# A change to a kernel

A Trainium2 kernel in raw Bass. Each change is traced through the code before it is run; then its result is given, and at the end why.

## The inputs

The reference program's inputs, by name, type and shape:

~~~text
L0_attn_x: float32 [16, 512, 128]
L0_attn_Wq: float32 [128, 512]
L0_attn_Wk: float32 [128, 512]
L0_attn_Wv: float32 [128, 512]
L0_attn_Wo: float32 [512, 128]
L0_ffn_w1_w: float32 [512, 128]
L0_ffn_w1_s: float32 [512]
L0_ffn_w2_w: float32 [512, 128]
L0_ffn_w2_s: float32 [512]
L0_ffn_h1_w: float32 [512, 512]
L0_ffn_h1_s: float32 [512]
L0_ffn_h2_w: float32 [512, 512]
L0_ffn_h2_s: float32 [512]
L0_ffn_w3_w: float32 [128, 512]
L0_ffn_w3_s: float32 [128]
~~~

## The kernel

This version passes the check below.

~~~python
from contextlib import ExitStack
import numpy as np
import concourse.bass as bass
from concourse import mybir
B, T, D = 16, 512, 128
H, DK = 16, 32
HID = 512
DECAY = 0.99
EPS = 1e-5
P = 128
NG = H // 4
NC = T // P
ITEMS = NG * NC
NU = NG * (NC - 1)
NM = HID // P
F32 = mybir.dt.float32
F32R = mybir.dt.float32r
ALU = mybir.AluOpType
ACT = mybir.ActivationFunctionType
NEWTON = 1
ROOT_STEPS = 2 + 5 * NEWTON
LOAD, LN1, XT, PROJ = -16, -15, -10, -8
LOAD_RES, WO, LN2A, LN2B, XT2, W12, H1, H2, W3, LN3 = 8, 19, 20, 21, 22, 23, 25, 29, 33, 34
FIRST_LOOPED, END_LOOPED = 3, B - 1
FIRST, END = -1, B + 2
def fills(slot):
    out = []
    for kind, off in (("w3", W3), ("wo", WO), ("xt2", XT2), ("xt", XT)):
        if off % ITEMS == slot:
            out.append((kind, 0, off))
    for kind, off in (("h1", H1), ("h2", H2)):
        for m in range(NM):
            if (off + m) % ITEMS == slot:
                out.append((kind, m, off + m))
    for m in range(NM):
        if (W12 + m // 2) % ITEMS == slot:
            out += [("gate", m, W12 + m // 2), ("up", m, W12 + m // 2)]
    for g in range(NG):
        off = PROJ + 4 * g
        for n, use in enumerate([("left", 2 * g), ("left", 2 * g + 1), ("kv", 2 * g), ("kv", 2 * g + 1)]):
            if (off + n // 2) % ITEMS == slot:
                out.append((*use, off + n // 2))
    return out
def mid_fills(slot):
    return fills(slot)[:(len(fills(slot)) + 1) // 2]
def end_fills(slot):
    return fills(slot)[(len(fills(slot)) + 1) // 2:]
RING = [(s, *use) for s in range(ITEMS) for use in fills(s)]
assert len(RING) % 2 == 0
def constants():
    k = DECAY ** -np.arange(T, dtype=np.float64)
    r, t = np.arange(P)[:, None], np.arange(P)[None, :]
    tri = (r <= t).astype(np.float64)
    p_mask = np.stack([tri / k[c * P:(c + 1) * P][None, :] for c in range(NC)], 1)
    d_mask = tri * (DECAY ** (t - r).astype(np.float64) - 1.0)
    quad = np.arange(P) // DK
    right_scale = np.where((quad % 2 == 1)[:, None], k[None, :], 1.0)
    tok_kappa = k.reshape(NC, P).T
    eps_t = EPS * k.reshape(NC, P).T ** 4
    sk = np.zeros((P, 2, 2, DK))
    e = np.zeros((P, 2, DK))
    for row in range(P):
        h, part = quad[row] // 2, quad[row] % 2
        sk[row, h] = 1.0 if part == 0 else 0.0
        if part:
            sk[row, h, 0] = -1.0
        e[row, h] = 1.0
    out = {"c_tri": tri, "c_pmask": p_mask.reshape(P, NC * P), "c_dmask": d_mask,
           "c_rscale": right_scale, "c_kappa": tok_kappa, "c_eps": eps_t,
           "c_kappa1": np.stack([tok_kappa, np.ones((P, NC))], 2).reshape(P, -1),
           "c_small": np.tile(np.repeat([-0.5, 1.5, EPS, 1.0], NC), (P, 1)),
           "c_sk": sk.reshape(P, -1), "c_e": e.reshape(P, -1), "c_id": np.eye(P)}
    return {n: np.ascontiguousarray(a.astype(np.float32)) for n, a in out.items()}
def build(nc, x, w_left, w_kv, w_o, w_1, w_2, h_1, h_2, w_3, f_1, f_2, f_h1, f_h2, f_3, tables, out):
    with ExitStack() as ctx:
        def sb(name, shape, dt=F32):
            return ctx.enter_context(nc.sbuf_tensor(name, shape, dt))
        def bank(name):
            return ctx.enter_context(nc.psum_tensor(name, [P, 512], F32))
        def sem(name):
            return ctx.enter_context(nc.semaphore(name))
        def halves(name, n):
            return sb(name + "_hi", [P, n], F32R), sb(name + "_lo", [P, n], F32R)
        wl, wkv = halves("wl", 8 * P), halves("wkv", 2 * 512)
        w1, w2 = halves("w1", HID), halves("w2", HID)
        wh1, wh2 = halves("wh1", NM * HID), halves("wh2", NM * HID)
        wo = sb("wo", [P, NG, D])
        w3 = sb("w3", [P, NM, D])
        sc1, sc2, sch1, sch2 = (sb(n, [P, NM]) for n in ("sc1", "sc2", "sch1", "sch2"))
        tri, dmask = sb("tri", [P, P]), sb("dmask", [P, P])
        pmask = sb("pmask", [P, NC, P])
        rscale = sb("rscale", [P, T])
        kappa, eps_t = sb("kappa", [P, NC]), sb("eps_t", [P, NC])
        kappa1 = sb("kappa1", [P, NC, 2])
        skmask = sb("skmask", [P, 2, 2 * DK])
        emask = sb("emask", [P, 2, DK])
        ident = sb("ident", [P, P])
        small, held = sb("small", [P, 4, NC]), sb("held", [P, 1])
        xin, x2 = sb("xin", [P, NC, D]), sb("x2", [P, NC, D])
        xn2 = sb("xn2", [P, NC, D])
        stats, mv = sb("stats", [P, 4, NC, 6]), sb("mv", [P, 4, NC, 2])
        rstd, newton = sb("rstd", [P, 4, NC]), sb("newton", [P, 4, NC])
        xt, xt2 = halves("xt", T), halves("xt2", T)
        left, right = sb("left", [P, NG, 2, T]), sb("right", [P, NG, 2, T])
        kn, vn = sb("kn", [P, NG, NC, P]), sb("vn", [P, NG, NC, P])
        kk = sb("kk", [P, 2, 4, 2, DK])
        pm, dm, wt = sb("pm", [P, 2, 4, P]), sb("dm", [P, 2, 4, P]), sb("wt", [P, 2, 4, P])
        skbd = sb("skbd", [P, 2, 2, 2 * DK])
        ebd = sb("ebd", [P, 2, 2, DK])
        qpn = sb("qpn", [P, 2, 2, P])
        ot = sb("ot", [P, NG, T])
        silu = sb("silu", [P, HID])
        pre = sb("pre", [P, 2, T])
        hid, gel = halves("hid", NM * T), halves("gel", NM * T)
        gel2 = sb("gel2", [P, NM, T])
        outt = gel2[:, 0, :].rearrange("p (c d) -> p c d", c=NC)
        ps_aw = ctx.enter_context(nc.psum_tensor("ps_aw", [P, 2, 512], F32))
        ps_x, ps_o = bank("ps_x"), bank("ps_o")
        ps_sk, ps_e = bank("ps_sk"), bank("ps_e")
        ps_f = [bank("ps_f0"), bank("ps_f1")]
        aw_v = ps_aw[:].rearrange("p k (w r t) -> p w r k t", w=2, r=2)
        a_v, w_v = aw_v[:, 0], aw_v[:, 1]
        x_v = ps_x[:, 0:2 * P].rearrange("p (r t) -> p r t", r=2)
        t_v = ps_o[:, P:3 * P].rearrange("p (r t) -> p r t", r=2)
        sk_v = ps_sk[:, 0:4 * DK].rearrange("p (r f) -> p r f", r=2)
        e_v = ps_e[:, 0:2 * DK].rearrange("p (r f) -> p r f", r=2)
        f_v = [b[:].rearrange("p (c d) -> p c d", c=4) for b in ps_f]
        s_const, s_hi, s_split, s_w3s = sem("const_loaded"), sem("weights_hi"), sem("weights_split"), sem("w3_scaled")
        s_x, s_xr, s_out = sem("x_loaded"), sem("xres_loaded"), sem("out_stored")
        s_ln = [sem(f"ln{i}_step") for i in range(4)]
        s_xt, s_xhi, s_xlo = sem("xt_ready"), sem("xt_hi"), sem("xt_lo")
        s_xt2, s_x2hi, s_x2lo = sem("xt2_ready"), sem("xt2_hi"), sem("xt2_lo")
        s_left, s_kv = sem("left_ready"), sem("kv_ready")
        s_leftc, s_rightc, s_kn, s_vn = sem("left_copied"), sem("right_copied"), sem("k_copied"), sem("v_copied")
        s_kk = sem("kappa_k")
        s_a, s_m = sem("scores_ready"), sem("scores_masked")
        s_xr_, s_p, s_d = sem("pd_ready"), sem("p_copied"), sem("d_copied")
        s_sk, s_skbd = sem("sk_ready"), sem("sk_spread")
        s_t, s_qpn = sem("qp_turned"), sem("qp_copied")
        s_w, s_wt = sem("weights_ready"), sem("weights_masked")
        s_o, s_ot = sem("o_ready"), sem("o_copied")
        s_e, s_ebd = sem("e_ready"), sem("e_spread")
        s_y, s_x2 = sem("y_ready"), sem("x2_added")
        s_gate, s_up, s_silu, s_h = sem("gate_ready"), sem("up_ready"), sem("silu_done"), sem("h_done")
        s_hhi, s_hlo = sem("pre_hi"), sem("pre_lo")
        s_h1, s_g1, s_h2, s_g2 = sem("h1_ready"), sem("gelu1_done"), sem("h2_ready"), sem("gelu2_done")
        s_w3, s_fin = sem("w3_ready"), sem("out_added")
        s_q = sem("q_copied")
        s_yc, s_w3c = sem("y_copied"), sem("w3_copied")
        s_root = [sem(f"ln{i}_root_step") for i in range(4)]
        def count(bb, per, index):
            return bb * per + (index + 1)
        def due(n):
            return not isinstance(n, int) or n > 0
        def has(it, off):
            return not isinstance(it, int) or 0 <= it - off // ITEMS < B
        def batch(it, off):
            return it - off // ITEMS
        def items(it, slot, lag):
            j = slot - lag
            bb = it if j >= 0 else it - 1
            if isinstance(bb, int) and not 0 <= bb < B:
                return None
            j %= ITEMS
            return bb, j, j // NC, j % NC
        def runs(eng, body):
            for it in range(FIRST, FIRST_LOOPED):
                body(it)
            with eng.Fori(FIRST_LOOPED, END_LOOPED) as it:
                body(it)
            for it in range(END_LOOPED, END):
                body(it)
        def freed_by(kind, n):
            return {
                "xt": [(s_xhi, 1, 0), (s_xlo, 1, 0)],
                "xt2": [(s_x2hi, 1, 0), (s_x2lo, 1, 0)],
                "left": [(s_leftc, 8, n)],
                "kv": [(s_kn, 8, n), (s_vn, 8, n)],
                "wo": [(s_yc, 1, 0)], "w3": [(s_w3c, 1, 0)],
                "gate": [(s_silu, 4, n)], "up": [(s_h, 4, n)],
                "h1": [(s_g1, 4, n)], "h2": [(s_g2, 4, n)],
            }[kind]
        def ring_place(kind, n):
            return next(i for i, u in enumerate(RING) if u[1:3] == (kind, n))
        def fill_bank(kind, n):
            return ring_place(kind, n) % 2
        def wait_bank_free(pe, it, kind, n):
            i = ring_place(kind, n)
            for back in range(2, 3 * len(RING), 2):
                turn, at = divmod(i - back, len(RING))
                _, pkind, pn, poff = RING[at]
                pit = it + turn
                if isinstance(pit, int) and not 0 <= pit - poff // ITEMS < B:
                    if pit < FIRST:
                        return
                    continue
                for s, per, index in freed_by(pkind, pn):
                    pe.wait_ge(s, count(batch(pit, poff), per, index))
                return
        NCONST = 11 + 4 + 3
        block = ctx.enter_context(nc.Block())
        def flat(tile):
            return tile.rearrange("p a b -> p (a b)")
        ffn_stage = [gel2[:, i, :] for i in range(NM)] + [ot[:, i, :] for i in range(NG)] + [pre[:, i, :] for i in range(2)]
        parts = [(w_1, w1), (w_2, w2)] + [(src[:, k * HID:(k + 1) * HID], [x_[:, k * HID:(k + 1) * HID] for x_ in pair])
                                          for src, pair in ((h_1, wh1), (h_2, wh2)) for k in range(NM)]
        raw = [(w_left, flat(left[:, 2]), wl), (w_kv, flat(left[:, 3]), wkv)] + [
            (src, stage, pair) for (src, pair), stage in zip(parts, ffn_stage)]
        raw3 = right[:, 3, 0, :].rearrange("p (m d) -> p m d", m=NM)
        row3 = right[:, 3, 1, 0:D]
        NRAW = len(raw)
        s_raw = [sem(f"raw_weights{n}_loaded") for n in range(NRAW)]
        @block.sync
        def _(sp):
            consts = [(tri[:], "c_tri"), (dmask[:], "c_dmask"), (pmask[:].rearrange("p c t -> p (c t)"), "c_pmask"),
                      (rscale[:], "c_rscale"), (kappa[:], "c_kappa"), (eps_t[:], "c_eps"),
                      (skmask[:].rearrange("p a b -> p (a b)"), "c_sk"), (emask[:].rearrange("p a b -> p (a b)"), "c_e"),
                      (ident[:], "c_id"), (small[:].rearrange("p a b -> p (a b)"), "c_small"),
                      (kappa1[:].rearrange("p a b -> p (a b)"), "c_kappa1")]
            def load(it):
                if has(it, LOAD):
                    bb = batch(it, LOAD)
                    if due(seen := count(bb, 1, -1)):
                        sp.wait_ge(s_xt, seen)
                    sp.dma_start(xin[:], x[bb].rearrange("(c p) d -> p c d", p=P)).then_inc(s_x, 16)
            def body(it):
                for slot in range(ITEMS):
                    if slot == LOAD % ITEMS and it is not FIRST:
                        load(it)
                    if slot == LOAD_RES % ITEMS and has(it, LOAD_RES):
                        bb = batch(it, LOAD_RES)
                        if due(seen := count(bb, 1, -1)):
                            sp.wait_ge(s_xt2, seen)
                        sp.dma_start(xn2[:], x[bb].rearrange("(c p) d -> p c d", p=P)).then_inc(s_xr, 16)
                    if slot == LN3 % ITEMS and has(it, LN3):
                        bb = batch(it, LN3)
                        sp.wait_ge(s_fin, count(bb, 1, 0))
                        sp.dma_start(out[bb].rearrange("(c p) d -> p c d", p=P), outt).then_inc(s_out, 16)
            load(FIRST)
            for n, (src, stage, _) in enumerate(raw[:2]):
                sp.dma_start(stage, src).then_inc(s_raw[n], 16)
            for n, (dst, name) in enumerate(consts):
                sp.dma_start(dst, tables[name]).then_inc(s_const, 16)
            for dst, src in ((sc1, f_1), (sc2, f_2), (sch1, f_h1), (sch2, f_h2)):
                sp.dma_start(dst[:], src).then_inc(s_const, 16)
            sp.dma_start(wo[:], w_o.rearrange("(g p) d -> p g d", p=P)).then_inc(s_const, 16)
            sp.dma_start(raw3, w_3.rearrange("(m p) d -> p m d", p=P)).then_inc(s_const, 16)
            sp.dma_start(row3, f_3).then_inc(s_const, 16)
            for n, (src, stage, _) in enumerate(raw[2:], 2):
                sp.dma_start(stage, src).then_inc(s_raw[n], 16)
            runs(sp, body)
            sp.wait_ge(s_out, 16 * B)
        @block.tensor
        def _(pe):
            mm = nc.tensor.matmul
            def three(dst, lo_hi_l, lo_hi_r, start=True, stop=True):
                (lh, ll), (rh, rl) = lo_hi_l, lo_hi_r
                mm(dst, ll, rh, start=start, stop=False)
                mm(dst, lh, rl, start=False, stop=False)
                return mm(dst, lh, rh, start=False, stop=stop)
            def scores(bb, j, g, c):
                n = count(bb, ITEMS, j)
                if c == 0:
                    pe.wait_ge(s_leftc, count(bb, 8, 2 * g + 1))
                    pe.wait_ge(s_rightc, count(bb, 8, 2 * g + 1))
                if due(seen := n - 1):
                    pe.wait_ge(s_m, seen)
                if due(seen := n - 3):
                    pe.wait_ge(s_wt, seen)
                for h in range(4):
                    r, q = h // 2, 64 * (h % 2) + DK
                    m = mm(a_v[:, r, h % 2, :], left[q:q + DK, g, r, c * P:(c + 1) * P],
                           right[q:q + DK, g, r, c * P:(c + 1) * P], start=True, stop=True)
                m.then_inc(s_a, 1)
            def pd(bb, j, g, c):
                n, b2 = count(bb, ITEMS, j), j % 2
                if c == 0:
                    pe.wait_ge(s_kn, count(bb, 8, 2 * g + 1))
                else:
                    if due(seen := count(bb, NU, 3 * g + c - 1)):
                        pe.wait_ge(s_skbd, seen)
                pe.wait_ge(s_m, n)
                if due(seen := n - 1):
                    pe.wait_ge(s_p, seen)
                if due(seen := n - 1):
                    pe.wait_ge(s_d, seen)
                for r in range(2):
                    if c:
                        mm(x_v[:, r, :], skbd[:, r].rearrange("p a b -> p (a b)"), right[:, g, r, c * P:(c + 1) * P],
                           start=True, stop=False, skip_group_check=True)
                    for part, src in ((0, dm), (1, pm)):
                        for hh in range(2):
                            q, h = 64 * hh + DK * part, 2 * r + hh
                            m = mm(x_v[q:q + DK, r, :], kn[:, g, c, h * DK:(h + 1) * DK], src[:, b2, h, :],
                                   start=(c == 0), stop=True, skip_group_check=True)
                m.then_inc(s_xr_, 1)
            def update_sk(bb, j, g, c):
                u = 3 * g + c
                pe.wait_ge(s_kk, count(bb, NU, u))
                if due(seen := count(bb, NU, u - 1)):
                    pe.wait_ge(s_skbd, seen)
                for r in range(2):
                    for hh in range(2):
                        h, q = 2 * r + hh, 64 * hh
                        kh = kn[:, g, c, h * DK:(h + 1) * DK]
                        mm(sk_v[q:q + DK, r, :], kh, kk[:, u % 2, h].rearrange("p a b -> p (a b)"),
                           start=(c == 0 and r == 0), stop=True, skip_group_check=True)
                        m = mm(sk_v[q + DK:q + 2 * DK, r, 0:DK], kh, kh, start=(c == 0 and r == 0), stop=True,
                               skip_group_check=True)
                m.then_inc(s_sk, 1)
            def turn_qp(bb, j, g, c):
                u = 3 * g + c
                pe.wait_ge(s_p, count(bb, ITEMS, j))
                if due(seen := count(bb, NU, u - 1)):
                    pe.wait_ge(s_qpn, seen)
                if due(seen := count(bb, ITEMS, j) - 2):
                    pe.wait_ge(s_ot, seen)
                for r in range(2):
                    m = nc.tensor.transpose(t_v[:, r, :], left[:, g, r, c * P:(c + 1) * P], ident[:])
                m.then_inc(s_t, 1)
            def weights(bb, j, g, c, newest):
                n = count(bb, ITEMS, j)
                if newest:
                    pe.wait_ge(s_m, count(newest[0], ITEMS, newest[1]))
                pe.wait_ge(s_p, n)
                pe.wait_ge(s_d, n)
                if due(seen := n - 1):
                    pe.wait_ge(s_wt, seen)
                for h in range(4):
                    r, q = h // 2, 64 * (h % 2)
                    m = mm(w_v[:, r, h % 2, :], left[q:q + 64, g, r, c * P:(c + 1) * P],
                           right[q:q + 64, g, r, c * P:(c + 1) * P], start=True, stop=True)
                m.then_inc(s_w, 1)
            def outputs(bb, j, g, c):
                n, b2 = count(bb, ITEMS, j), j % 2
                if c == 0:
                    pe.wait_ge(s_vn, count(bb, 8, 2 * g + 1))
                else:
                    if due(seen := count(bb, NU, 3 * g + c - 1)):
                        pe.wait_ge(s_ebd, seen)
                pe.wait_ge(s_wt, n)
                if due(seen := n - 1):
                    pe.wait_ge(s_ot, seen)
                if c:
                    for r in range(2):
                        mm(ps_o[64 * r:64 * r + 64, 0:P], ebd[:, r].rearrange("p a b -> p (a b)"),
                           right[:, g, r, c * P:(c + 1) * P], start=True, stop=False, skip_group_check=True)
                for h in range(4):
                    m = mm(ps_o[DK * h:DK * h + DK, 0:P], vn[:, g, c, h * DK:(h + 1) * DK], wt[:, b2, h, :],
                           start=(c == 0), stop=True, skip_group_check=True)
                m.then_inc(s_o, 1)
            def update_e(bb, j, g, c):
                u = 3 * g + c
                pe.wait_ge(s_qpn, count(bb, NU, u))
                if due(seen := count(bb, NU, u - 1)):
                    pe.wait_ge(s_ebd, seen)
                for r in range(2):
                    for hh in range(2):
                        h = 2 * r + hh
                        m = mm(e_v[64 * hh:64 * hh + 64, r, :], qpn[:, u % 2, r, 64 * hh:64 * hh + 64],
                               vn[:, g, c, h * DK:(h + 1) * DK], start=(c == 0 and r == 0), stop=True,
                               skip_group_check=True)
                m.then_inc(s_e, 1)
            def cols(pair, a, b):
                return pair[0][:, a:b], pair[1][:, a:b]
            def fill(it, kind, n, off):
                bb = batch(it, off)
                wait_bank_free(pe, it, kind, n)
                f = fill_bank(kind, n)
                dst = ps_f[f]
                if kind in ("xt", "xt2"):
                    src, s, t = (xin, s_ln[0], s_xt) if kind == "xt" else (xn2, s_ln[2], s_xt2)
                    pe.wait_ge(s, count(bb, 3, 2))
                    for c in range(NC):
                        m = nc.tensor.transpose(f_v[f][:, c, :], src[:, c, :], ident[:])
                    m.then_inc(t, 1)
                elif kind == "left":
                    pe.wait_ge(s_xlo, count(bb, 1, 0))
                    three(dst[:], cols(wl, n * P, (n + 1) * P), (xt[0][:], xt[1][:])).then_inc(s_left, 1)
                elif kind == "kv":
                    pe.wait_ge(s_xlo, count(bb, 1, 0))
                    g = n // 2
                    for i in range(2):
                        c = 2 * (n % 2) + i
                        m = three(dst[:, 256 * i:256 * i + 256], cols(xt, c * P, (c + 1) * P), cols(wkv, 256 * g, 256 * g + 256))
                    m.then_inc(s_kv, 1)
                elif kind == "wo":
                    if due(seen := count(bb, ITEMS, ITEMS - 1)):
                        pe.wait_ge(s_ot, seen)
                    for c in range(NC):
                        for g in range(NG):
                            m = mm(f_v[f][:, c, :], ot[:, g, c * P:(c + 1) * P], wo[:, g, :], start=(g == 0), stop=(g == NG - 1))
                    m.then_inc(s_y, 1)
                elif kind in ("gate", "up"):
                    pe.wait_ge(s_x2lo, count(bb, 1, 0))
                    w, s = (w1, s_gate) if kind == "gate" else (w2, s_up)
                    if isinstance(bb, int) and bb == 0 and n == 0:
                        pe.wait_ge(s_split, NRAW)
                        pe.wait_ge(s_w3s, 1)
                    three(dst[:], cols(w, n * P, (n + 1) * P), (xt2[0][:], xt2[1][:])).then_inc(s, 1)
                elif kind in ("h1", "h2"):
                    w, src, s = (wh1, hid, s_h1) if kind == "h1" else (wh2, gel, s_h2)
                    for k in range(NM):
                        if n == 0:
                            pe.wait_ge(s_hlo, count(bb, 8, k + (4 if kind == "h2" else 0)))
                        m = three(dst[:], cols(w, k * HID + n * P, k * HID + (n + 1) * P), cols(src, k * T, (k + 1) * T),
                                  start=(k == 0), stop=(k == NM - 1))
                    m.then_inc(s, 1)
                elif kind == "w3":
                    pe.wait_ge(s_g2, count(bb, 4, 3))
                    for c in range(NC):
                        for k in range(NM):
                            m = mm(f_v[f][:, c, :], gel2[:, k, c * P:(c + 1) * P], w3[:, k, :], start=(k == 0), stop=(k == NM - 1))
                    m.then_inc(s_w3, 1)
            def body(it):
                for slot in range(ITEMS):
                    i0, i1, i2, i3 = (items(it, slot, lag) for lag in range(4))
                    if i0:
                        scores(*i0)
                    if i1:
                        pd(*i1)
                        if i1[3] < NC - 1:
                            update_sk(*i1)
                    if i2 and i2[3] < NC - 1:
                        turn_qp(*i2)
                    for kind, n, off in mid_fills(slot):
                        if has(it, off):
                            fill(it, kind, n, off)
                    if i2:
                        weights(*i2, i0)
                    if i3:
                        if i2 and i2[3] < NC - 1:
                            pe.wait_ge(s_qpn, count(i2[0], NU, 3 * i2[2] + i2[3]))
                        outputs(*i3)
                        if i3[3] < NC - 1:
                            update_e(*i3)
                    for kind, n, off in end_fills(slot):
                        if has(it, off):
                            fill(it, kind, n, off)
            pe.wait_ge(s_const, 16 * NCONST)
            pe.wait_ge(s_split, 2)
            runs(pe, body)
        @block.scalar
        def _(act):
            fn = nc.scalar.activation
            def body(it):
                for slot in range(ITEMS):
                    i1, i2, i3 = (items(it, slot, lag) for lag in (1, 2, 3))
                    if i1:
                        bb, j, g, c = i1
                        act.wait_ge(s_xr_, count(bb, ITEMS, j))
                        for hh in range(2):
                            q = 64 * hh + DK
                            m = fn(left[q:q + DK, g, :, c * P:(c + 1) * P], x_v[q:q + DK, :, :], ACT.Copy)
                        m.then_inc(s_p, 1)
                        for hh in range(2):
                            q = 64 * hh
                            m = fn(right[q:q + DK, g, :, c * P:(c + 1) * P], x_v[q:q + DK, :, :], ACT.Copy)
                        m.then_inc(s_d, 1)
                    if i2 and i2[3] < NC - 1:
                        bb, j, g, c = i2
                        u = 3 * g + c
                        act.wait_ge(s_t, count(bb, NU, u))
                        if due(seen := count(bb, NU, u - 2)):
                            act.wait_ge(s_e, seen)
                        fn(qpn[:, u % 2], t_v[:, :, :], ACT.Copy).then_inc(s_qpn, 1)
                    for kind, n, off in mid_fills(slot):
                        if has(it, off):
                            fill(it, kind, n, off)
                    if i3:
                        bb, j, g, c = i3
                        act.wait_ge(s_o, count(bb, ITEMS, j))
                        if c == 0:
                            if due(seen := count(bb, 1, -1)):
                                act.wait_ge(s_y, seen)
                        fn(ot[:, g, c * P:(c + 1) * P], ps_o[:, 0:P], ACT.Copy).then_inc(s_ot, 1)
                    for kind, n, off in end_fills(slot):
                        if has(it, off):
                            fill(it, kind, n, off)
                    if isinstance(it, int) and it == FIRST and 6 <= slot < 6 + NRAW - 2:
                        high_half(slot - 4)
            def fill(it, kind, n, off):
                bb = batch(it, off)
                f = fill_bank(kind, n)
                src = ps_f[f][:]
                if kind == "xt":
                    act.wait_ge(s_xt, count(bb, 1, 0))
                    if due(seen := count(bb, 8, -1)):
                        act.wait_ge(s_kv, seen)
                    if due(seen := count(bb, 1, -1)):
                        act.wait_ge(s_xlo, seen)
                    fn(xt[0][:], src, ACT.Copy).then_inc(s_xhi, 1)
                elif kind == "xt2":
                    act.wait_ge(s_xt2, count(bb, 1, 0))
                    if due(seen := count(bb, 4, -1)):
                        act.wait_ge(s_up, seen)
                    if due(seen := count(bb, 1, -1)):
                        act.wait_ge(s_x2lo, seen)
                    fn(xt2[0][:], src, ACT.Copy).then_inc(s_x2hi, 1)
                elif kind == "left":
                    g = n // 2
                    act.wait_ge(s_left, count(bb, 8, n))
                    if due(seen := count(bb, ITEMS, 4 * g + 3 - ITEMS)):
                        act.wait_ge(s_w, seen)
                    fn(left[:, g, n % 2, :], src, ACT.Copy)
                    if due(seen := count(bb, ITEMS, 4 * g + 3 - ITEMS)):
                        act.wait_ge(s_o, seen)
                    fn(right[:, g, n % 2, :], src, ACT.Copy).then_inc(s_q, 1)
                    act.wait_ge(s_q, count(bb, 8, n))
                    for hh in range(2):
                        q = 64 * hh
                        m = fn(right[q + DK:q + 2 * DK, g, n % 2, :], ps_f[f][q:q + DK, :], ACT.Copy)
                    m.then_inc(s_leftc, 1)
                elif kind == "wo":
                    act.wait_ge(s_y, count(bb, 1, 0))
                    if due(seen := count(bb, 1, -1)):
                        act.wait_ge(s_fin, seen)
                    fn(x2[:].rearrange("p c d -> p (c d)"), src, ACT.Copy).then_inc(s_yc, 1)
                elif kind == "w3":
                    act.wait_ge(s_w3, count(bb, 1, 0))
                    fn(gel2[:, 0, :], src, ACT.Copy).then_inc(s_w3c, 1)
                elif kind == "kv":
                    g = n // 2
                    act.wait_ge(s_kv, count(bb, 8, n))
                    if due(seen := count(bb, ITEMS, 4 * g + 3 - ITEMS)):
                        act.wait_ge(s_xr_, seen)
                    v = src.rearrange("p (i k d) -> p i k d", i=2, k=2)
                    c = 2 * (n % 2)
                    fn(kn[:, g, c:c + 2, :], v[:, :, 0, :], ACT.Copy).then_inc(s_kn, 1)
                elif kind == "gate":
                    act.wait_ge(s_gate, count(bb, 4, n))
                    if due(seen := count(bb, 4, n - 1)):
                        act.wait_ge(s_h, seen)
                    fn(silu[:], src, ACT.Silu, scale=sc1[:, n:n + 1]).then_inc(s_silu, 1)
                elif kind == "h1":
                    act.wait_ge(s_h1, count(bb, 4, n))
                    if due(seen := count(bb, 8, 4 + n - 2)):
                        act.wait_ge(s_hlo, seen)
                    fn(pre[:, n % 2, :], src, ACT.Gelu, scale=sch1[:, n:n + 1]).then_inc(s_g1, 1)
                elif kind == "h2":
                    act.wait_ge(s_h2, count(bb, 4, n))
                    if due(seen := 16 * count(bb, 1, -1)):
                        act.wait_ge(s_out, seen)
                    fn(gel2[:, n, :], src, ACT.Gelu, scale=sch2[:, n:n + 1]).then_inc(s_g2, 1)
            def high_half(n):
                _, stage, (hi, _) = raw[n]
                act.wait_ge(s_raw[n], 16)
                fn(hi[:], stage, ACT.Copy).then_inc(s_hi, 1)
            for n in range(2):
                high_half(n)
            act.wait_ge(s_const, 16 * NCONST)
            runs(act, body)
        @block.vector
        def _(dve):
            tt, ts = nc.vector.tensor_tensor, nc.vector.tensor_scalar
            def per_head(m):
                return m.unsqueeze(1).unsqueeze(1).to_broadcast([P, 2, 2, P])
            def pairs(tile):
                return tile.rearrange("p (r k) t -> p r k t", r=2)
            LNS = (("ln1", LN1, s_x, 16, xin, xin), ("ln2a", LN2A, s_yc, 1, x2, x2), ("ln2b", LN2B, s_x2, 1, x2, xn2),
                   ("ln3", LN3, s_w3c, 1, outt, outt))
            def moments(which, bb):
                s, (_, _, made, step, src, _) = s_ln[which], LNS[which]
                dve.wait_ge(made, step * count(bb, 1, 0))
                for c in range(NC):
                    m = nc.vector.bn_stats(stats[:, which, c, :], src[:, c, :])
                m.then_inc(s, 1)
                dve.wait_ge(s, count(bb, 3, 0))
                nc.vector.tensor_copy(held[:], small[:, 0, 0:1])
                for c in range(NC):
                    m = nc.vector.bn_aggr(mv[:, which, c, :], stats[:, which, c, :])
                m.then_inc(s, 1)
            def normalise(which, bb):
                s, (_, _, _, _, src, dst) = s_ln[which], LNS[which]
                dve.wait_ge(s_root[which], count(bb, ROOT_STEPS, ROOT_STEPS - 1))
                for c in range(NC):
                    m = ts(dst[:, c, :], src[:, c, :], mv[:, which, c, 0:1], rstd[:, which, c:c + 1], ALU.subtract, ALU.mult)
                m.then_inc(s, 1)
            def body(it):
                for slot in range(ITEMS):
                    i0, i1, i2, i3 = (items(it, slot, lag) for lag in range(4))
                    if i0:
                        bb, j, g, c = i0
                        n = count(bb, ITEMS, j)
                        dve.wait_ge(s_a, n)
                        if due(seen := n - 2):
                            dve.wait_ge(s_xr_, seen)
                        tt(pairs(pm[:, j % 2]), a_v, per_head(pmask[:, c, :]), ALU.mult)
                        tt(pairs(dm[:, j % 2]), a_v, per_head(dmask[:]), ALU.mult).then_inc(s_m, 1)
                    if i1:
                        bb, j, g, c = i1
                        if c < NC - 1:
                            dve.wait_ge(s_sk, count(bb, NU, 3 * g + c))
                            for r in range(2):
                                m = tt(skbd[:, r], sk_v[:, r, :].unsqueeze(1).to_broadcast([P, 2, 2 * DK]), skmask[:], ALU.mult)
                            m.then_inc(s_skbd, 1)
                    for which, (_, off, *_) in enumerate(LNS):
                        if slot == off % ITEMS and has(it, off):
                            moments(which, batch(it, off))
                    for kind, n, off in mid_fills(slot):
                        if has(it, off):
                            fill(it, kind, n, off)
                    if i2:
                        bb, j, g, c = i2
                        n = count(bb, ITEMS, j)
                        dve.wait_ge(s_w, n)
                        if due(seen := n - 2):
                            dve.wait_ge(s_o, seen)
                        tt(pairs(wt[:, j % 2]), w_v, per_head(tri[:]), ALU.mult).then_inc(s_wt, 1)
                    if i3 and i3[3] < NC - 1:
                        bb, j, g, c = i3
                        dve.wait_ge(s_e, count(bb, NU, 3 * g + c))
                        for r in range(2):
                            m = tt(ebd[:, r], e_v[:, r, :].unsqueeze(1).to_broadcast([P, 2, DK]), emask[:], ALU.mult)
                        m.then_inc(s_ebd, 1)
                    for kind, n, off in end_fills(slot):
                        if has(it, off):
                            fill(it, kind, n, off)
                    for which, (_, off, *_) in enumerate(LNS):
                        if slot == off % ITEMS and has(it, off):
                            normalise(which, batch(it, off))
                    if isinstance(it, int) and it == FIRST and 6 <= slot < 6 + NRAW - 2:
                        low_half(slot - 4)
            def fill(it, kind, n, off):
                bb = batch(it, off)
                f = fill_bank(kind, n)
                src = ps_f[f][:]
                if kind in ("xt", "xt2"):
                    hi, lo = xt if kind == "xt" else xt2
                    dve.wait_ge(s_xhi if kind == "xt" else s_x2hi, count(bb, 1, 0))
                    tt(lo[:], src, hi[:].bitcast(F32), ALU.subtract).then_inc(s_xlo if kind == "xt" else s_x2lo, 1)
                elif kind == "kv":
                    g = n // 2
                    dve.wait_ge(s_kn, count(bb, 8, n))
                    if due(seen := count(bb, ITEMS, 4 * g + 3 - ITEMS)):
                        dve.wait_ge(s_o, seen)
                    v = src.rearrange("p (i k d) -> p i k d", i=2, k=2)
                    c = 2 * (n % 2)
                    tt(vn[:, g, c:c + 2, :], v[:, :, 1, :], kappa[:, c:c + 2].unsqueeze(2).to_broadcast([P, 2, P]),
                       ALU.mult).then_inc(s_vn, 1)
                elif kind == "up":
                    dve.wait_ge(s_up, count(bb, 4, n))
                    dve.wait_ge(s_silu, count(bb, 4, n))
                    if due(seen := count(bb, 8, n - 2)):
                        dve.wait_ge(s_hlo, seen)
                    nc.vector.scalar_tensor_tensor(out=pre[:, n % 2, :], in0=src, scalar=sc2[:, n:n + 1], in1=silu[:],
                                                   op0=ALU.mult, op1=ALU.mult).then_inc(s_h, 1)
            def low_half(n):
                _, stage, (hi, lo) = raw[n]
                dve.wait_ge(s_hi, n + 1)
                tt(lo[:], stage, hi[:].bitcast(F32), ALU.subtract).then_inc(s_split, 1)
            nc.vector.memset(ps_sk[:], 0.0)
            for n in range(2):
                low_half(n)
            dve.wait_ge(s_const, 16 * NCONST)
            tt(w3[:], raw3, row3.unsqueeze(1).to_broadcast([P, NM, D]), ALU.mult).then_inc(s_w3s, 1)
            runs(dve, body)
        @block.gpsimd
        def _(pool):
            tt = nc.gpsimd.tensor_tensor
            def root(which, bb):
                s, step = s_root[which], iter(range(ROOT_STEPS))
                v, y, z = mv[:, which, :, 1], rstd[:, which, :], newton[:, which, :]
                pool.wait_ge(s_ln[which], count(bb, 3, 1))
                def then(ins):
                    i = next(step)
                    ins.then_inc(s, 1)
                    if i < ROOT_STEPS - 1:
                        pool.wait_ge(s, count(bb, ROOT_STEPS, i))
                minus_half, three_halves, eps = (small[:, i, :] for i in range(3))
                then(tt(v, v, eps_t[:] if which == 1 else eps, ALU.add))
                then(tt(y, v, minus_half, ALU.pow))
                for _ in range(NEWTON):
                    then(tt(z, y, y, ALU.mult))
                    then(tt(z, z, v, ALU.mult))
                    then(tt(z, z, minus_half, ALU.mult))
                    then(tt(z, z, three_halves, ALU.add))
                    then(tt(y, y, z, ALU.mult))
            def body(it):
                for slot in range(ITEMS):
                    i0 = items(it, slot, 0)
                    if i0 and i0[3] < NC - 1:
                        bb, j, g, c = i0
                        u = 3 * g + c
                        pool.wait_ge(s_kn, count(bb, 8, 2 * g + c // 2))
                        if due(seen := count(bb, NU, u - 2)):
                            pool.wait_ge(s_sk, seen)
                        tt(kk[:, u % 2], kn[:, g, c, :].rearrange("p (h d) -> p h d", h=4).unsqueeze(2).to_broadcast([P, 4, 2, DK]),
                           kappa1[:, c, :].unsqueeze(1).unsqueeze(3).to_broadcast([P, 4, 2, DK]), ALU.mult).then_inc(s_kk, 1)
                    for which, off in enumerate((LN1, LN2A, LN2B, LN3)):
                        if slot == off % ITEMS and has(it, off):
                            root(which, batch(it, off))
                    if slot == LN2A % ITEMS and has(it, LN2A):
                        bb = batch(it, LN2A)
                        pool.wait_ge(s_ln[1], count(bb, 3, 2))
                        pool.wait_ge(s_xr, 16 * count(bb, 1, 0))
                        tt(x2[:], x2[:], xn2[:], ALU.add).then_inc(s_x2, 1)
                    if slot == LN3 % ITEMS and has(it, LN3):
                        bb = batch(it, LN3)
                        pool.wait_ge(s_ln[3], count(bb, 3, 2))
                        tt(outt, outt, x2[:], ALU.add).then_inc(s_fin, 1)
                    for kind, n, off in fills(slot):
                        if kind == "left" and has(it, off):
                            bb = batch(it, off)
                            pool.wait_ge(s_leftc, count(bb, 8, n))
                            tt(right[:, n // 2, n % 2, :], right[:, n // 2, n % 2, :], rscale[:], ALU.mult).then_inc(s_rightc, 1)
                        if kind in ("up", "h1") and has(it, off):
                            bb = batch(it, off)
                            i = n + (4 if kind == "h1" else 0)
                            (hi, lo), made, used = (hid, s_h, s_h1) if kind == "up" else (gel, s_g1, s_h2)
                            hi, lo = (y[:, n * T:(n + 1) * T] for y in (hi, lo))
                            pool.wait_ge(made, count(bb, 4, n))
                            if due(seen := count(bb, 4, -1)):
                                pool.wait_ge(used, seen)
                            if due(seen := count(bb, 8, i - 8)):
                                pool.wait_ge(s_hlo, seen)
                            tt(hi, pre[:, n % 2, :], small[:, 3, 0:1].to_broadcast([P, T]), ALU.mult).then_inc(s_hhi, 1)
                            pool.wait_ge(s_hhi, count(bb, 8, i))
                            tt(lo, pre[:, n % 2, :], hi.bitcast(F32), ALU.subtract).then_inc(s_hlo, 1)
            pool.wait_ge(s_const, 16 * NCONST)
            runs(pool, body)
def kernel(**inputs):
    import concourse.bacc as bacc
    from concourse.bass_utils import run_bass_kernel_spmd
    a = {n.removeprefix("L0_"): np.asarray(v) for n, v in inputs.items()}
    wq, wk, wv = (a[f"attn_W{n}"].reshape(D, H, DK) for n in "qkv")
    arrays = {
        "x": a["attn_x"],
        "w_left": np.stack([wq, wk], 2).reshape(D, 8 * P),
        "w_kv": np.stack([wk.reshape(D, NG, P), wv.reshape(D, NG, P)], 2).reshape(D, 2 * 512),
        "w_o": a["attn_Wo"],
        "w_1": a["ffn_w1_w"].T, "w_2": a["ffn_w2_w"].T,
        "h_1": a["ffn_h1_w"].T.reshape(NM, P, HID).transpose(1, 0, 2).reshape(P, NM * HID),
        "h_2": a["ffn_h2_w"].T.reshape(NM, P, HID).transpose(1, 0, 2).reshape(P, NM * HID),
        "w_3": a["ffn_w3_w"].T,
        "f_1": a["ffn_w1_s"].reshape(NM, P).T, "f_2": a["ffn_w2_s"].reshape(NM, P).T,
        "f_h1": a["ffn_h1_s"].reshape(NM, P).T, "f_h2": a["ffn_h2_s"].reshape(NM, P).T,
        "f_3": np.broadcast_to(a["ffn_w3_s"][None, :], (P, D)),
    }
    arrays = {n: np.ascontiguousarray(v) for n, v in arrays.items()}
    names = list(arrays)
    arrays |= constants()
    nc = bacc.Bacc("TRN2", target_bir_lowering=False, num_devices=1)
    aps = {n: nc.dram_tensor(n, v.shape, F32, kind="ExternalInput").ap() for n, v in arrays.items()}
    out = nc.dram_tensor("out", (B, T, D), F32, kind="ExternalOutput").ap()
    build(nc, *[aps[n] for n in names], {n: v for n, v in aps.items() if n.startswith("c_")}, out)
    r = run_bass_kernel_spmd(nc, [arrays], core_ids=[0])
    return r.results[0]["out"]
~~~

## The check

Each version is built for the chip and then run in the instruction-level simulator with its race detector on. The run must end, and the outputs must be finite and agree with the reference within bounds. A version can fail by a data race, a semaphore race, a deadlock, NaN or inf, wrong values, a read of memory that it has not written, or a refusal by the build. The simulator fills memory that was never written with NaN and refuses most reads of bytes that still belong to an earlier tile.

## Change 1, to the kernel above

~~~diff
--- before.py
+++ after.py
@@ -95,6 +95,7 @@
         skmask = sb("skmask", [P, 2, 2 * DK])
         emask = sb("emask", [P, 2, DK])
         ident = sb("ident", [P, P])
+        low_top, flag = sb("low_top", [P, 4]), sb("flag", [1, 1])
         small, held = sb("small", [P, 4, NC]), sb("held", [P, 1])
         xin, x2 = sb("xin", [P, NC, D]), sb("x2", [P, NC, D])
         xn2 = sb("xn2", [P, NC, D])
@@ -146,6 +147,7 @@
         s_h1, s_g1, s_h2, s_g2 = sem("h1_ready"), sem("gelu1_done"), sem("h2_ready"), sem("gelu2_done")
         s_w3, s_fin = sem("w3_ready"), sem("out_added")
         s_q = sem("q_copied")
+        s_low, s_flag = sem("low_halves_reduced"), sem("flag_ready")
         s_yc, s_w3c = sem("y_copied"), sem("w3_copied")
         s_root = [sem(f"ln{i}_root_step") for i in range(4)]
         def count(bb, per, index):
@@ -163,8 +165,8 @@
                 return None
             j %= ITEMS
             return bb, j, j // NC, j % NC
-        def runs(eng, body):
-            for it in range(FIRST, FIRST_LOOPED):
+        def runs(eng, body, first=FIRST):
+            for it in range(first, FIRST_LOOPED):
                 body(it)
             with eng.Fori(FIRST_LOOPED, END_LOOPED) as it:
                 body(it)
@@ -253,10 +255,11 @@
         @block.tensor
         def _(pe):
             mm = nc.tensor.matmul
-            def three(dst, lo_hi_l, lo_hi_r, start=True, stop=True):
+            def three(dst, lo_hi_l, lo_hi_r, start=True, stop=True, low_zero=False):
                 (lh, ll), (rh, rl) = lo_hi_l, lo_hi_r
-                mm(dst, ll, rh, start=start, stop=False)
-                mm(dst, lh, rl, start=False, stop=False)
+                if not low_zero:
+                    mm(dst, ll, rh, start=start, stop=False)
+                mm(dst, lh, rl, start=start and low_zero, stop=False)
                 return mm(dst, lh, rh, start=False, stop=stop)
             def scores(bb, j, g, c):
                 n = count(bb, ITEMS, j)
@@ -363,7 +366,7 @@
                 m.then_inc(s_e, 1)
             def cols(pair, a, b):
                 return pair[0][:, a:b], pair[1][:, a:b]
-            def fill(it, kind, n, off):
+            def fill(it, kind, n, off, low_zero):
                 bb = batch(it, off)
                 wait_bank_free(pe, it, kind, n)
                 f = fill_bank(kind, n)
@@ -397,14 +400,14 @@
                     if isinstance(bb, int) and bb == 0 and n == 0:
                         pe.wait_ge(s_split, NRAW)
                         pe.wait_ge(s_w3s, 1)
-                    three(dst[:], cols(w, n * P, (n + 1) * P), (xt2[0][:], xt2[1][:])).then_inc(s, 1)
+                    three(dst[:], cols(w, n * P, (n + 1) * P), (xt2[0][:], xt2[1][:]), low_zero=low_zero).then_inc(s, 1)
                 elif kind in ("h1", "h2"):
                     w, src, s = (wh1, hid, s_h1) if kind == "h1" else (wh2, gel, s_h2)
                     for k in range(NM):
                         if n == 0:
                             pe.wait_ge(s_hlo, count(bb, 8, k + (4 if kind == "h2" else 0)))
                         m = three(dst[:], cols(w, k * HID + n * P, k * HID + (n + 1) * P), cols(src, k * T, (k + 1) * T),
-                                  start=(k == 0), stop=(k == NM - 1))
+                                  start=(k == 0), stop=(k == NM - 1), low_zero=low_zero)
                     m.then_inc(s, 1)
                 elif kind == "w3":
                     pe.wait_ge(s_g2, count(bb, 4, 3))
@@ -412,7 +415,7 @@
                         for k in range(NM):
                             m = mm(f_v[f][:, c, :], gel2[:, k, c * P:(c + 1) * P], w3[:, k, :], start=(k == 0), stop=(k == NM - 1))
                     m.then_inc(s_w3, 1)
-            def body(it):
+            def body(it, low_zero=False):
                 for slot in range(ITEMS):
                     i0, i1, i2, i3 = (items(it, slot, lag) for lag in range(4))
                     if i0:
@@ -425,7 +428,7 @@
                         turn_qp(*i2)
                     for kind, n, off in mid_fills(slot):
                         if has(it, off):
-                            fill(it, kind, n, off)
+                            fill(it, kind, n, off, low_zero)
                     if i2:
                         weights(*i2, i0)
                     if i3:
@@ -436,10 +439,17 @@
                             update_e(*i3)
                     for kind, n, off in end_fills(slot):
                         if has(it, off):
-                            fill(it, kind, n, off)
+                            fill(it, kind, n, off, low_zero)
             pe.wait_ge(s_const, 16 * NCONST)
             pe.wait_ge(s_split, 2)
-            runs(pe, body)
+            body(FIRST)
+            body(FIRST + 1)
+            pe.wait_ge(s_flag, 1)
+            low_max = pe.value_load(flag[0:1, 0:1].bitcast(mybir.dt.int32))
+            with pe.If(low_max == 0):
+                runs(pe, lambda it: body(it, True), FIRST + 2)
+            with pe.Else():
+                runs(pe, body, FIRST + 2)
         @block.scalar
         def _(act):
             fn = nc.scalar.activation
@@ -621,6 +631,12 @@
                             normalise(which, batch(it, off))
                     if isinstance(it, int) and it == FIRST and 6 <= slot < 6 + NRAW - 2:
                         low_half(slot - 4)
+                    if isinstance(it, int) and it == FIRST + 1 and slot == 0:
+                        dve.wait_ge(s_split, NRAW)
+                        for i, (_, lo) in enumerate((w1, w2, wh1, wh2)):
+                            m = nc.vector.tensor_reduce(low_top[:, i:i + 1], lo[:].bitcast(F32), mybir.AxisListType.X,
+                                                        ALU.max, apply_absolute_value=True)
+                        m.then_inc(s_low, 1)
             def fill(it, kind, n, off):
                 bb = batch(it, off)
                 f = fill_bank(kind, n)
@@ -678,6 +694,9 @@
                     then(tt(y, y, z, ALU.mult))
             def body(it):
                 for slot in range(ITEMS):
+                    if isinstance(it, int) and it == FIRST + 1 and slot == 4:
+                        pool.wait_ge(s_low, 1)
+                        nc.gpsimd.tensor_reduce(flag[:], low_top[:], mybir.AxisListType.XYZWC, ALU.max).then_inc(s_flag, 1)
                     i0 = items(it, slot, 0)
                     if i0 and i0[3] < NC - 1:
                         bb, j, g, c = i0
~~~

### Trace

1. The hunks in the diff's order.
 - SBUF: `low_top` [128, 4] and `flag` [1, 1], both F32.
 - Semaphores: `s_low`, `s_flag`.
 - `runs` gains `first=FIRST`.
 - `three` gains `low_zero`, which drops `mm(dst, ll, rh, ...)` and moves the start flag.
 - PE `fill` gains `low_zero`; it reaches `three` for gate, up, h1 and h2.
 - PE `body` gains `low_zero=False` and passes it at both fill sites.
 - PE main: two bodies, a wait on `s_flag`, `value_load`, then `runs` under If and again under Else.
 - DVE: four `tensor_reduce` at `it == FIRST + 1`, slot 0.
 - Pool: one `tensor_reduce` at `it == FIRST + 1`, slot 4.

2. Space. The new tiles cost 20 bytes per partition before padding. The largest parts of the old total are weights 57,344, `left`/`right` 32,768, `hid`/`gel` 32,768, and `kn`/`vn` 16,384. With everything else the old total is about 205,400 bytes, against the about 208 KiB that the Trainium skill gives as usable. About 7 KiB remains, and 20 bytes fit. Two more semaphores bring the count to 74; of the 256 on the core some are reserved.

3. Trips of `runs`. FIRST = -1, FIRST_LOOPED = 3, END_LOOPED = 15, END = 18. The old PE ran -1, 0, 1, 2, the loop 3..14, then 15, 16, 17. The new PE runs -1 and 0 explicitly, then `runs(..., FIRST + 2)`: range(1, 3) gives 1 and 2, then 3..14 and 15..17. No trip is lost or doubled, since only one branch executes. The other engines keep the default first. Increments of `s_a`, `s_xr_`, `s_gate` and the rest therefore keep their totals in either branch.

4. Does any fill that reads w1, w2, wh1 or wh2 happen in trips -1 or 0, before the choice? `has(it, off)` needs `it - off // 16 >= 0`. W12 = 22 gives 22 // 16 = 1, so the first gate is at it = 1. H1 = 25 also gives 1; H2 = 29..32 gives 1 or 2. None comes before it = 1, and `pe.wait_ge(s_split, NRAW)` still stands at bb = 0, n = 0 inside each branch's it = 1 trip.

5. Accumulation with `low_zero` True. For gate, start=True: the first issued is `mm(dst, lh, rl, start=True and True, stop=False)`, then `mm(dst, lh, rh, start=False, stop=True)`. The bank starts cleared and the second adds. For h1, k = 0: start=True on the lh·rl product; k = 1, 2, 3: `start and low_zero` is False, so they add; stop is set only at k = 3. With `low_zero` False: ll·rh carries start, and `start and low_zero` is False, as before. "left" and "kv" call `three` without the argument, so they keep three products. That matters because wl and wkv are not covered by the flag.

6. Is the dropped term really zero? `enumerate((w1, w2, wh1, wh2))` unpacks `(_, lo)`, each the [128, n] low tile: 512, 512, 2048, 2048 columns. The maximum of absolute values per partition goes to columns 0..3, all four of `low_top`. The pool reduce takes the maximum over partitions and columns. If that is zero, every low value is zero and ll·rh adds exactly 0. If it is not, Else runs the full form. Values are right whichever branch is taken.

7. The integer test: `flag[0:1, 0:1].bitcast(int32)` compared with 0. The value is a maximum of absolute values, so zero is +0.0, bits 0. A positive float has nonzero bits. The test is exact.

8. Do the DVE reads see written low halves? NRAW = 2 + 2 + 8 = 12. `low_half(slot - 4)` runs at slots 6..15 of trip -1, n = 2..11, plus n = 0, 1 before; each increments `s_split` by one, total 12. At trip 0, slot 0, `dve.wait_ge(s_split, NRAW)` waits for all twelve. The Trainium skill warns that a same-engine read after write on the vector engine needs a semaphore; this wait is that semaphore. The low tiles are not written again.

9. `low_top` and `flag`. Four reduces write disjoint columns; only the last carries `then_inc(s_low, 1)`. The Trainium skill describes the vector queue as strict FIFO, and the unchanged moments code signals a group by its last instruction in the same form; this signal covers the earlier three insofar as completions keep that order. Pool waits `s_low >= 1`, which also orders DVE's writes against all eight cores. `flag` is written by one pool instruction, its increment rides on that instruction, and PE waits `s_flag >= 1` before `value_load`. Neither tile is rewritten, so no later write-after-read exists. All bytes read were written.

10. Could the new waits close a cycle? PE waits for `s_flag` after trip 0. Pool raises it at trip 0, slot 4, after `s_low` from DVE at the end of trip 0, slot 0. DVE slot 0 needs `s_a` for item 0, which PE issues in its trip 0 slot 0, before the wait. That score needs `s_leftc` and `s_rightc` of trip -1 fills (PROJ = -8, slot 8). `s_split` = 12 needs ACT's `high_half` in trip -1 and the raw DMAs. Pool slots 0..3 of trip 0 need `s_kn` from trip -1 or early fills plus LN1 root at slot 1, whose x load depends on `s_xt` of an earlier batch. No edge points to PE trip 1. DVE, ACT and Pool may stall waiting for PE trip 1, yet their slots up to 4 lie before that. No cycle.

11. Operand legality. DVE reduces SBUF F32 along the free axis, which the engine supports. Pool reduces across partitions, which the Trainium skill names as its own work; input and output are SBUF, never PSUM. `low_top` is F32 and `flag` is 4-byte aligned. PE reads `flag` into a register after the semaphore. Whether the builder accepts `pe.If`/`pe.Else` around a `Fori` is outside the printed lines, as the If/Else code itself is not shown; nothing printed conflicts with it.

12. Neighbours. DVE's reduces stand after `low_half` and before slot 1; they touch no PSUM and only add time. Pool's reduce writes only `flag`. Branches do not alter bank use: `wait_bank_free` and `ring_place` depend on integers and `it`, the same in both.

13. Forecast: no fault follows from the printed lines. The riskiest new access is the DVE read of the low halves together with the register load of `flag`; `dve.wait_ge(s_split, NRAW)` and `pe.wait_ge(s_flag, 1)` close them. The remaining doubt is a builder rule on the control flow or the XYZWC reduce. The version is expected to pass.

Verdict before the run: it passes the check (chance of passing: 82 in 100).

### Result

The version passed the check.

## Why change 1 passed

A near version failed with a data race:

~~~text
RaceCondition: Single-core race (core 0)
READ(wh1_lo) without proper synchronization with prior op WRITE(wh1_lo) which is DVE instruction #24, but this READ is only synchronized with DVE instructions through #23.
Prior Instruction I-12543 : DVE TensorTensor wait:S[weights_hi]>=6 out=[dt.float32r@wh1_lo_set+512:[[2048, 128], [1, 512]]] in=[dt.float32@gel2_set+1536:[[2048, 128], [1, 512]], dt.float32@wh1_hi_set+512:[[2048, 128], [1, 512]]] op=AluOpType.subtract  update:S[weights_split]++1
[cut]
~~~

From that version to this one:

~~~diff
--- before.py
+++ after.py
@@ -633,4 +633,5 @@
                         low_half(slot - 4)
                     if isinstance(it, int) and it == FIRST + 1 and slot == 0:
+                        dve.wait_ge(s_split, NRAW)
                         for i, (_, lo) in enumerate((w1, w2, wh1, wh2)):
                             m = nc.vector.tensor_reduce(low_top[:, i:i + 1], lo[:].bitcast(F32), mybir.AxisListType.X,
~~~

The riskiest place is the new DVE read. Four `tensor_reduce` instructions read `lo[:].bitcast(F32)` of `w1`, `w2`, `wh1` and `wh2`, which `low_half` wrote on the same engine one trip earlier. The skill's VectorE page says program order does not make a same-engine read after write safe. `dve.wait_ge(s_split, NRAW)` supplies the order: `raw` has 2 + 2 + 8 = 12 entries, each `low_half` adds one to `s_split`, so the wait passes only when all twelve subtractions have finished.

The near version lacks that one line. Its message names a READ of `wh1_lo` against the write at `wh1_lo_set+512`, synchronised with DVE only through #23, where the write is #24. That writer waits for `weights_hi` >= 6, which is `low_half(5)`, the second block of `wh1`.

Before the change the only printed readers of these low tiles were PE's matmuls, behind `pe.wait_ge(s_split, NRAW)` at batch 0, n = 0. That wait is on PE and does not order the DVE's own reads.

The rest follows from the code. The first gate fill is in trip 1, after the choice. `start and low_zero` moves the clearing flag to the first matmul issued. `Else` keeps all three products if any low half is nonzero.

The trace in hindsight. The forecast was right. Step 8 decided it: it counted `s_split` to 12 and named `dve.wait_ge(s_split, NRAW)` as the order that a same-engine read needs, which the near version's message confirms. Step 10's list for Pool slots 0..3 is incomplete: slot 0 also waits on `s_leftc` for two left fills, and item 2 on `s_sk`; neither edge reaches PE trip 1, so its finding stands. Step 11 left builder acceptance of `pe.If`/`pe.Else` around `Fori` open, and step 13 added the `XYZWC` reduce; the pass settles both for build and simulator. Which branch executed is not printed, so the other branch's values are not run. Neither run was on a chip.

To carry over. When a change adds a VectorE read of a tile that VectorE itself wrote earlier, look for a wait on that engine that covers the last write, or an explicit drain; a wait on another engine that consumes the tile does not by itself order it.
